# A change to a kernel

A Trainium2 kernel in raw Bass. Each change is traced through the code before it is run; then its result is given, and at the end why.

## The inputs

From the reference program:

~~~python
kernel_name = 'mk_prb_d1_jaxref_r4_af325e'
_drawn_inputs = setup_inputs
def setup_inputs(seed: int=0):
    np.random.seed(seed)
    _w = jnp.asarray
    def _L0_attn_setup():
        import jax, jax.numpy as jnp
        import numpy as np
        B, T, C = (4, 1024, 256)
        H = 16
        D = C // H
        W_SCALE = 0.02
        key = jax.random.key(seed)
        ks = jax.random.split(key, 9)
        inp = {'x': jax.random.normal(ks[0], (B, T, C), dtype=jnp.float32)}
        for i, nm in enumerate(['q', 'k', 'v', 'o']):
            inp[f'W{nm}'] = jax.random.normal(ks[1 + i], (C, C), dtype=jnp.float32) * W_SCALE
            inp[f'b{nm}'] = jnp.zeros((C,), dtype=jnp.float32)
        return inp
    _L0_attn_in = _L0_attn_setup()
    def _L0_ffn_setup():
        import jax, jax.numpy as jnp
        import numpy as np
        TOP_K = 2
        key = jax.random.key(seed)
        k1, k2, k3, k4 = jax.random.split(key, 4)
        B, T, D, F, E = (2, 256, 256, 512, 8)
        x = jax.random.normal(k1, (B, T, D), dtype=jnp.float32)
        Wg = jax.random.normal(k2, (D, E), dtype=jnp.float32) * 0.02
        W1 = jax.random.normal(k3, (E, D, F), dtype=jnp.float32) * 0.02
        W2 = jax.random.normal(k4, (E, F, D), dtype=jnp.float32) * 0.02
        return {'x': x, 'Wg': Wg, 'W1': W1, 'W2': W2}
    _L0_ffn_in = _L0_ffn_setup()
    _d = {'L0_attn_x': _L0_attn_in['x'], 'L0_attn_Wq': _L0_attn_in['Wq'], 'L0_attn_bq': _L0_attn_in['bq'], 'L0_attn_Wk': _L0_attn_in['Wk'], 'L0_attn_bk': _L0_attn_in['bk'], 'L0_attn_Wv': _L0_attn_in['Wv'], 'L0_attn_bv': _L0_attn_in['bv'], 'L0_attn_Wo': _L0_attn_in['Wo'], 'L0_attn_bo': _L0_attn_in['bo'], 'L0_ffn_Wg': _L0_ffn_in['Wg'], 'L0_ffn_W1': _L0_ffn_in['W1'], 'L0_ffn_W2': _L0_ffn_in['W2']}
    _x0 = _d['L0_attn_x']
    _d['L0_attn_x'] = jax.random.normal(jax.random.fold_in(jax.random.key(seed), 1), (4, 2048, 256), dtype=_x0.dtype)
    del _x0
    return _d
def setup_inputs(seed=0):
    import zlib
    import numpy as np
    out = dict(_drawn_inputs(seed))
    spreads = {'L0_attn_bq': (0.0, 2.0),
     'L0_attn_bk': (0.0, 2.0),
     'L0_attn_bv': (0.0, 0.1),
     'L0_attn_bo': (0.0, 0.1)}
    factors = {'L0_attn_Wq': 33.694, 'L0_attn_Wk': 23.467, 'L0_attn_Wv': 8.0}
    for name, (base, spread) in spreads.items():
        noise = np.random.default_rng([zlib.crc32(name.encode()), seed]).standard_normal(out[name].shape)
        drawn = base * np.exp(spread * noise) if base else spread * noise
        out[name] = jnp.asarray(drawn.astype(out[name].dtype))
    for name, factor in factors.items():
        out[name] = (out[name] * factor).astype(out[name].dtype)
    return out
~~~

## The kernel

This version passes the check below. Parts that the changes do not touch are left out, as marked.

~~~python
from contextlib import ExitStack
import concourse.bass as bass
from concourse import mybir
ALU = mybir.AluOpType
ACT = mybir.ActivationFunctionType
AX = mybir.AxisListType
F32 = mybir.dt.float32
F32R = mybir.dt.float32r
BF16 = mybir.dt.bfloat16
I32 = mybir.dt.int32
U32 = mybir.dt.uint32
P = 128
# ... lines 13 to 18 left out
BLOCK = 256
SUB = BLOCK // P
# ... lines 21 to 25 left out
QRING = 7
KRING = 3
XR = 3
TAIL = 10
FRONT_UNIT = 4
# ... lines 31 to 36 stand in the diff
    E, _, F = w1.shape
    HALVES = C // P
    D = C // HEADS
    GROUPS = B * T // GT
    GB = T // GT
    NT = GB * TILES
    TT = GROUPS * TILES
    UNITS = TT // UT
    FC = F // P
    FU = FC // 2
    PAIRS = CHOICES * B * T
    BLOCKS = (PAIRS - E) // BLOCK + E
    FRONT = BLOCK
    REGION = FRONT + B * T
# ... lines 51 to 54 left out
    assert E == TOP and FC == 4 and NT == 2 * UT and 4 * CHUNKS == TT and BLOCKS % STEP == STEP - 1
# ... lines 56 to 64 left out
    def broadcast(v):
        return v.rearrange("(a n) -> a n", a=1).to_broadcast([P, v.shape[0]])
    pairs_dram = nc.dram_tensor("rows_by_expert", (E * REGION, ROW), F32, kind="Internal").ap()
    ctx = ExitStack()
    with ctx:
        def sb(stack, name, shape, dt=F32):
            return stack.enter_context(nc.sbuf_tensor(name, shape, dt))
        def pb(stack, name, shape, dt=F32):
            return stack.enter_context(nc.psum_tensor(name, shape, dt))
        def sem(name):
            return ctx.enter_context(nc.semaphore(name))
        ident = sb(ctx, "ident", [P, P])
        w2s = sb(ctx, "w2s", [P, 2, E, FC, C], F32R)
        expert_of = sb(ctx, "expert_of", [P, BLOCKS], I32)
        row_of = sb(ctx, "row_of", [P, BLOCKS], I32)
        landed_by = sb(ctx, "landed_by", [P, BLOCKS], I32)
        done_rows = sb(ctx, "done_rows", [P, BLOCKS])
# ... lines 82 to 87 left out
        ones_all = sb(c, "ones_all", [P, P], F32R)
# ... lines 89 to 95 left out
        kvm = sb(c, "kvm", [P, HALVES, P])
        ms = sb(c, "ms", [P, 2, HALVES, C], F32R)
        chosen = sb(c, "chosen", [P, CHOICES, UT, E], BF16)
        either = sb(c, "either", [P, UT + 1, E], BF16)
        slot_base = sb(c, "slot_base", [P, E])
# ... lines 101 to 107 stand in the diff
        qs_last = sb(table, "qs_last", [P, 2, HALVES, GT], F32R)
        weighed_late = sb(table, "weighed_late", [P, TILES, C])
        pairs_f = sb(table, "pairs_f", [P, E])
        pairs_i = sb(table, "pairs_i", [P, E], I32)
        blocks_i = sb(table, "blocks_i", [P, E], I32)
        blocks_f = sb(table, "blocks_f", [P, E])
# ... lines 114 to 128 stand in the diff
        wkq = sb(a, "wkq", [P, 2, HALVES, KG + C], F32R)
        minus_half = sb(a, "minus_half", [P, TILES])
        xt = sb(a, "xt", [P, 2, TILES, C])
        stats = sb(a, "stats", [P, 2, TILES, 6])
        moments = sb(a, "moments", [P, 2, TILES, 2])
# ... lines 134 to 149 left out
        before = sb(a, "before", [P, P], BF16)
# ... lines 151 to 155 left out
        order = sb(a, "order", [P, SUB])
# ... lines 157 to 161 left out
        hts = sb(f, "hts", [P, 2, 2, FC, BLOCK], F32R)
        w1b = sb(f, "w1b", [P, 2, FU, HALVES, 2, BLOCK], F32R)
        w1raw = sb(f, "w1raw", [P, 2, HALVES, F])
        xg = sb(f, "xg", [P, 2, SUB, ROW])
        xgs = sb(f, "xgs", [P, 2, 2, HALVES, BLOCK], F32R)
# ... lines 167 to 182 left out
            with ExitStack() as stack:
                return [pb(stack, *s) for s in shapes]
        ps_t, ps_g, ps_kq, ps_o, ps_m = psums(
            ("ps_t", [P, HALVES, GT]), ("ps_g", [P, HALVES, GT]), ("ps_kq", [P, 2, GT]),
            ("ps_o", [P, 2, C]), ("ps_m", [P, GT]))
# ... lines 188 to 193 stand in the diff
        proj_raw, biases_in, late_raw, proj_summed, bias_made, proj_made, proj_hi, proj_split = (
            sem(n) for n in ("proj_raw", "biases_in", "late_raw", "proj_summed", "bias_made", "proj_made", "proj_hi",
                             "proj_split"))
        bo_in, bo_hi, bo_lo, bo_moved = sem("bo_in"), sem("bo_hi"), sem("bo_lo"), sem("bo_moved")
        ffn_raw, ffn_hi, ffn_split = [sem("ffn_raw0"), sem("ffn_raw1")], sem("ffn_hi"), sem("ffn_split")
        x_in = [sem("x_in0"), sem("x_in1")]
        stats_ready, moments_ready, mean_ready, var_ready, rstd_ready, shift_ready = (
            sem(n) for n in ("stats_ready", "moments_ready", "mean_ready", "var_ready", "rstd_ready", "shift_ready"))
        xn_ready, xn_turned, xn_hi, xn_split = sem("xn_ready"), sem("xn_turned"), sem("xn_hi"), sem("xn_split")
        zk_ready, kneg_ready, kpos_ready = sem("zk_ready"), sem("kneg_ready"), sem("kpos_ready")
        z_ready, negative_ready, positive_ready, exp_ready, kq_ready, logits_copied, kx_used = (
            sem(n) for n in ("z_ready", "negative_ready", "positive_ready", "exp_ready", "kq_ready", "logits_copied", "kx_used"))
        g_copied, kb_made, g_turned, gt_copied, kv_ready, ksum_copied, kv_biased, kv_masked, m_ready, m_hi, m_split = (
            sem(n) for n in ("g_copied", "kb_made", "g_turned", "gt_copied", "kv_ready", "ksum_copied", "kv_biased",
                             "kv_masked", "m_ready", "m_hi", "m_split"))
        q_weighed, den_summed, den_clipped, den_inverted, q_scaled, q_turned, q_hi, q_split, o_ready, o_added = (
            sem(n) for n in ("q_weighed", "den_summed", "den_clipped", "den_inverted", "q_scaled", "q_turned", "q_hi",
                             "q_split", "o_ready", "o_added"))
        xr_in, out_stored = [sem(f"xr_in{k}") for k in range(XR)], [sem(f"out_stored{k}") for k in range(XR)]
        late_in, late_weighed = [sem(f"late_in{k}") for k in range(LATE)], sem("late_weighed")
        top_found, top_apart, top_exp, top_at, at_copied, den_made, chosen_ready, either_ready = (
            sem(n) for n in ("top_found", "top_apart", "top_exp", "top_at", "at_copied", "den_made", "chosen_ready",
                             "either_ready"))
        share_ready, weights_made, combine_written, token_written = (
            sem(n) for n in ("share_ready", "weights_made", "combine_written", "token_written"))
        rank_ready, slot_made, base_moved, slot_picked, slot_summed, slots_ready, front_counted, front_made, front_summed, fronts_ready = (
            sem(n) for n in ("rank_ready", "slot_made", "base_moved", "slot_picked", "slot_summed", "slots_ready",
# ... lines 221 to 227 stand in the diff
        factor_ready, token_ready = sem("factor_ready"), sem("token_ready")
        h_ready, h_hi, h_split = sem("h_ready"), sem("h_hi"), sem("h_split")
        y_ready, y_scaled, added = sem("y_ready"), sem("y_scaled"), [sem("added0"), sem("added1")]
        pool_passed = sem("pool_passed")
# ... lines 232 to 239 left out
        def blocks(eng, body):
            body(0, STEP, False)
            body(1, STEP, False)
            with eng.Fori(2, BLOCKS // STEP) as p:
                body(p, STEP, False)
            body(BLOCKS // STEP, BLOCKS % STEP, True)
        SLOTS = TT + NT + 17
        CONSTS, ROUTE_CONSTS = 5, 14
        ADDS = 16 * SUB
# ... lines 249 to 254 left out
        def attention(x, what, after=0):
# ... lines 256 to 273 left out
        def a_ended(eng):
            eng.wait_ge(kx_used, TT)
            eng.wait_ge(kq_ready, TT)
            eng.wait_ge(logits_copied, TT)
# ... lines 278 to 313 left out
        def _(sp):
# ... lines 315 to 321 left out
            sp.dma_start(bo_raw[:, :], bo.rearrange("(a n) -> a n", a=1).to_broadcast([2, C])).then_inc(bo_in, 16)
# ... lines 323 to 387 left out
            for k, s in enumerate(added):
                sp.wait_ge(s, ADDS * ((BLOCKS - k + 1) // 2))
        @block.gpsimd
        def _(pool):
            pool.memset(ident[:, :], 0.0).then_inc(built, 1)
# ... lines 393 to 400 left out
            def inverse_deviation(n):
# ... lines 402 to 404 left out
                pool.tensor_scalar(var_eps[:, :], moments[:, k, :, 1], EPS, None, ALU.add).then_inc(var_ready, 1)
                wait(pool, shift_ready, n)
                pool.tensor_scalar(minus_mean[:, :], moments[:, k, :, 0], -1.0, None, ALU.mult).then_inc(mean_ready, 1)
# ... lines 408 to 412 left out
                pool.tensor_tensor(shift[:, k], minus_mean[:, :], rstd[:, k], ALU.mult).then_inc(shift_ready, 1)
# ... lines 414 to 416 left out
            pool.affine_select(out=by_head, in_=by_head, compare_op=ALU.is_ge, fill=0.0, base=0,
                               pattern=[[-D, P // D], [0, D]], channel_multiplier=1).then_inc(built2, 1)
            pool.memset(ones_all[:, :].bitcast(F32), 1.0).then_inc(route_consts, 1)
            inverse_deviation(1)
            pool.wait_ge(built2, 1)
            pool.affine_select(out=by_head, in_=by_head, compare_op=ALU.is_ge, fill=0.0, base=D - 1,
                               pattern=[[D, P // D], [0, D]], channel_multiplier=-1).then_inc(route_consts, 1)
            def count(tensor, pattern, s, base=0, channel=0):
                pool.iota(tensor, pattern=pattern, base=base, channel_multiplier=channel,
                          allow_small_or_imprecise_dtypes=True).then_inc(s, 1)
            pool.memset(xa[:, :, :, ONE:ONE + 1].rearrange("p k t a -> p (k t) a"), 1.0).then_inc(route_consts, 1)
            pool.memset(before[:, :], 1.0).then_inc(built, 1)
            pool.memset(ones[:, :], 1.0).then_inc(route_consts, 1)
            pool.memset(either[:, UT], 0.0).then_inc(route_consts, 1)
            pool.memset(expert_before[:, :, :], 1.0).then_inc(built, 1)
            pool.wait_ge(built, 4)
            pool.affine_select(out=before[:, :], in_=before[:, :], compare_op=ALU.is_gt, fill=0.0, base=0,
                               pattern=[[1, P]], channel_multiplier=-1).then_inc(route_consts, 1)
            pool.affine_select(out=expert_before[:, :, :], in_=expert_before[:, :, :], compare_op=ALU.is_gt, fill=0.0,
                               base=0, pattern=[[1, E], [-1, E]], channel_multiplier=0).then_inc(route_consts, 1)
            count(expert_iota[:, :], [[1, E]], route_consts)
            count(region_base[:, :], [[REGION, E]], route_consts, FRONT)
# ... lines 439 to 445 stand in the diff
            def name_tokens(w):
                if w >= UNIT_RING:
                    unit_sent(pool, w - UNIT_RING)
                pool.iota(unit_rows(w)[:, :, TOKEN].rearrange("p (g t) -> p g t", t=TILES), pattern=[[GT, 2], [1, TILES]],
                          base=2 * GT * w, channel_multiplier=TILES, allow_small_or_imprecise_dtypes=True).then_inc(token_written, 1)
            def send_list(w):
                return [(slot_u[:, w % 2, c, t:t + 1], t) for t in range(SUB if w == FRONT_UNIT else 0, UT) for c in range(CHOICES)]
            def send(w, part, parts):
# ... lines 454 to 460 left out
                for index, t in todo[part * size:(part + 1) * size]:
                    pool.indirect_dma_start(pairs_dram, bass.IndirectOffsetOnAxis(ap=index, axis=0),
                                            xa[:, (2 * w + t // TILES) % XRING, t % TILES, :], None
                                            ).then_inc(sent[w % UNIT_RING], 16)
            def send_pads(k):
                t, e = divmod(k, E)
                pool.wait_ge(fronts_ready, 1)
                pool.indirect_dma_start(pairs_dram, bass.IndirectOffsetOnAxis(ap=front_u[:, t, e:e + 1], axis=0),
# ... lines 469 to 482 left out
            pool.wait_ge(table_ready, 4)
            pool.wait_ge(ksum_copied, B)
            pool.wait_ge(kq_ready, TT)
            for g in range(POOL_WEIGHS, GROUPS):
                pool.wait_ge(den_summed, g)
                pool.tensor_tensor(weighed_late[:, :, :], query_rows(g), ksum[:, :].unsqueeze(1).to_broadcast([P, TILES, C]),
                                   ALU.mult).then_inc(late_weighed, 1)
            for k, s in enumerate(out_stored):
                pool.wait_ge(s, 16 * len(range(k, 2 * GROUPS, XR)))
            pool.wait_ge(table_ready, 4)
            def step(p, count, last):
                for k in range(count):
                    b = STEP * p + k
                    if isinstance(b, int) and b <= 2:
                        wait(pool, added[(b + 1) % 2], ADDS * min(b, 1))
# ... lines 498 to 500 left out
                    wait(pool, added[k % 2], ADDS * (2 * p + k // 2))
# ... lines 502 to 504 left out
                    for s in range(SUB):
                        pool.indirect_dma_start(out_tokens, bass.IndirectOffsetOnAxis(ap=token_u[:, k, s:s + 1], axis=0),
                                                ys[:, k, s], None, compute_op=ALU.add).then_inc(added[k % 2], 16)
            blocks(pool, step)
        @block.scalar
        def _(act):
# ... lines 511 to 526 left out
            def key_parts(i):
                act.wait_ge(zk_ready, i + 1)
                wait(act, kx_used, i - KRING + 1)
                nc.scalar.activation(key_row(i), ps_k[:, 0:C], ACT.Relu, scale=-1.0).then_inc(kneg_ready, 1)
                wait(act, kq_ready, i - 1)
                nc.scalar.activation(positive[:, i % 2, 0], ps_k[:, 0:C], ACT.Relu).then_inc(kpos_ready, 1)
# ... lines 533 to 538 left out
            def copy_logits(i):
                w = i // UT
                wait(act, top_at, UT * (w - 1))
                nc.scalar.copy(logits[:, w % 2, i % UT], ps_k[:, C:KG]).then_inc(logits_copied, 1)
            def exponential(i):
                act.wait_ge(kneg_ready, i + 1)
# ... lines 545 to 563 left out
            def leading_q(g):
                wait(act, o_ready, 2 * (g if g <= TAIL else g - 1))
                if g > TAIL:
                    act.wait_ge(z_ready, TT)
# ... lines 568 to 583 left out
            def load_first(b):
# ... lines 585 to 587 left out
                act.dma_start(xg[:, b], pairs_dram[bass.ds(r, BLOCK), :].rearrange("(p s) c -> p s c", s=SUB)).then_inc(xg_in[b], 16)
            for at in range(SLOTS):
# ... lines 590 to 592 left out
                if at == FIRST_LOADS:
                    act.wait_ge(table_ready, 4)
# ... lines 595 to 662 left out
        def _(dve):
# ... lines 664 to 717 left out
            def weights(w):
                dve.wait_ge(top_exp, w + 1)
                wait(dve, share_ready, 2 * w)
                nc.vector.tensor_scalar(gden[:, :], gexp[:, :], 1.0, None, ALU.add).then_inc(den_made, 1)
# ... lines 722 to 725 left out
                nc.vector.tensor_tensor(share[:, 1], share[:, 0], gexp[:, :], ALU.mult).then_inc(share_ready, 1)
                dve.wait_ge(share_ready, 2 * w + 2)
                wait(dve, slot_summed, w)
                for c in range(CHOICES):
                    nc.vector.tensor_tensor(weight[:, c], chosen[:, c], over_experts(share[:, c]), ALU.mult).then_inc(weights_made, 1)
# ... lines 731 to 735 left out
            def slots(w):
# ... lines 737 to 740 left out
                nc.vector.tensor_tensor(slot_if[:, :, :], ps_rank[:, 0:UT],
                                        slot_base[:, :].unsqueeze(1).to_broadcast([P, UT, E]), ALU.add).then_inc(slot_made, 1)
                if front:
                    nc.vector.tensor_tensor(front_past[:, :], slot_base[:, :], region_base[:, :], ALU.subtract).then_inc(front_counted, 1)
                    dve.wait_ge(front_counted, 1)
                    nc.vector.tensor_tensor(front_f[:, :, :], order[:, :].unsqueeze(2).to_broadcast([P, SUB, E]),
                                            front_past[:, :].unsqueeze(1).to_broadcast([P, SUB, E]), ALU.add).then_inc(front_counted, 1)
                dve.wait_ge(slot_made, w + 1)
                nc.vector.tensor_tensor(slot_base[:, :], slot_base[:, :], ps_rank[:, UT], ALU.add).then_inc(base_moved, 1)
                dve.wait_ge(combine_written, w + 1)
                wait(dve, slot_summed, w)
                for c in range(CHOICES):
                    nc.vector.tensor_tensor(slot_of[:, c], chosen[:, c], slot_if[:, :, :], ALU.mult).then_inc(slot_picked, 1)
                if front:
                    dve.wait_ge(front_counted, 2)
                    nc.vector.scalar_tensor_tensor(out=front_f[:, :, :], in0=either[:, 0:SUB], scalar=-1.0, in1=front_f[:, :, :],
                                                   op0=ALU.add, op1=ALU.mult).then_inc(front_made, 1)
                dve.wait_ge(slot_picked, CHOICES * (w + 1))
                wait(dve, slots_ready, w)
                nc.vector.tensor_reduce(out=slot_f[:, :, :], in_=slot_of[:, :, :, :], axis=AX.X, op=ALU.add).then_inc(slot_summed, 1)
                if front:
                    dve.wait_ge(front_made, 1)
                    nc.vector.tensor_tensor(front_f[:, :, :], front_f[:, :, :], slot_if[:, 0:SUB], ALU.add).then_inc(front_summed, 1)
# ... lines 764 to 770 left out
            def copy_sums(s):
# ... lines 772 to 776 left out
                nc.vector.tensor_copy(kb[:, :, :], gs[:, :, C:C + 1].to_broadcast([P, HALVES, P])).then_inc(kb_made, 1)
            def mask_kv(s):
# ... lines 779 to 783 left out
                for h in range(HALVES):
                    cols = slice(h * P, (h + 1) * P)
                    nc.vector.scalar_tensor_tensor(out=kvm[:, h], in0=ksum[:, cols], scalar=bv_c[:, h:h + 1], in1=ps_m[:, cols],
                                                   op0=ALU.mult, op1=ALU.add).then_inc(kv_biased, 1)
                dve.wait_ge(kv_biased, HALVES * (s + 1))
                nc.vector.tensor_tensor(kvm[:, :, :], kvm[:, :, :], head_mask[:, :].unsqueeze(1).to_broadcast([P, HALVES, P]),
                                        ALU.mult).then_inc(kv_masked, 1)
            def rest_of_m(s):
                dve.wait_ge(m_hi, s + 1)
                nc.vector.tensor_tensor(ms[:, LO], ps_m[:, :].rearrange("p (h n) -> p h n", h=HALVES), ms[:, HI].bitcast(F32),
                                        ALU.subtract).then_inc(m_split, 1)
            def weigh(g):
# ... lines 796 to 801 left out
                if g < POOL_WEIGHS:
                    nc.vector.tensor_tensor(by_ksum[:, :, :], query_rows(g), ksum[:, :].unsqueeze(1).to_broadcast([P, TILES, C]),
                                            ALU.mult).then_inc(q_weighed, 1)
# ... lines 805 to 808 left out
                nc.vector.tensor_reduce(out=den[:, :, :], in_=by_ksum[:, :, :].rearrange("p t (h d) -> p t h d", d=D),
                                        axis=AX.X, op=ALU.add).then_inc(den_summed, 1)
# ... lines 811 to 816 left out
            def scale(g):
                dve.wait_ge(den_inverted, g + 1)
                by_dim = query_rows(g).rearrange("p t (h d) -> p t h d", d=D)
                nc.vector.tensor_tensor(by_dim, by_dim, inv[:, :, :].unsqueeze(3).to_broadcast([P, TILES, HEADS, D]),
                                        ALU.mult).then_inc(q_scaled, 1)
# ... lines 822 to 827 left out
            def add_attention(g, pair):
# ... lines 829 to 835 left out
                nc.vector.tensor_tensor(part, out_bank(g, pair), part, ALU.add).then_inc(o_added, 1)
# ... lines 837 to 844 left out
            nc.vector.scalar_tensor_tensor(out=bias_left[:, 0:KG], in0=bias_row[:, 0:KG], scalar=1.0 / C, in1=ps_k[:, 0:KG],
                                           op0=ALU.mult, op1=ALU.subtract).then_inc(bias_made, 1)
            nc.vector.scalar_tensor_tensor(out=bias_left[:, KG:KG + C], in0=bias_row[:, KG:KG + C], scalar=1.0 / C,
                                           in1=ps_q[:, 0:C], op0=ALU.mult, op1=ALU.subtract).then_inc(bias_made, 1)
            dve.wait_ge(bias_made, 2)
            nc.vector.tensor_tensor(staged, staged, bias_left.unsqueeze(1).to_broadcast([P, HALVES, KG + C]),
                                    ALU.add).then_inc(proj_made, 1)
            rest_of_xn(0)
            dve.wait_ge(proj_hi, 1)
            nc.vector.tensor_tensor(wkq[:, LO], staged, wkq[:, HI].bitcast(F32), ALU.subtract).then_inc(proj_split, 1)
            dve.wait_ge(bo_hi, 1)
            nc.vector.tensor_tensor(bo_low[:, :], bo_raw[:, :], bo_both[0:2, :].bitcast(F32), ALU.subtract).then_inc(bo_lo, 1)
            tile_stats(2, range(TILES))
            tile_moments(2)
            def tables():
                steps = [0]
                def then(ins):
                    ins.then_inc(t_step, 1)
                    steps[0] += 1
                    return steps[0]
                dve.wait_ge(base_moved, UNITS)
                dve.wait_ge(z_ready, TT)
                nc_v = nc.vector
                counted = then(nc_v.tensor_tensor(pairs_f[:, :], slot_base[:, :], region_base[:, :], ALU.subtract))
                dve.wait_ge(t_step, counted)
                done = then(nc_v.tensor_scalar(pairs_i[:, :], pairs_f[:, :], float(BLOCK - 1), None, ALU.add))
                then(nc_v.tensor_copy(steps_of[:, 1, 0:1], pairs_f[:, 0:1]))
                then(nc_v.memset(steps_of[:, 0, 0:1], 0.0))
                then(nc_v.tensor_tensor(steps_of[:, 1, 1:E], pairs_f[:, 1:E], pairs_f[:, 0:E - 1], ALU.subtract))
                dve.wait_ge(t_step, done)
                done = then(nc_v.tensor_scalar(blocks_i[:, :], pairs_i[:, :], 8, None, ALU.logical_shift_right))
                dve.wait_ge(t_step, done)
                done = then(nc_v.tensor_copy(blocks_f[:, :], blocks_i[:, :]))
                dve.wait_ge(t_step, done)
                done = then(nc_v.tensor_tensor(blocks_of_before[:, :, :], expert_before[:, :, :],
                                               blocks_f[:, :].unsqueeze(1).to_broadcast([P, E, E]), ALU.mult))
                then(nc_v.tensor_copy(steps_of[:, 0, 1:E], blocks_f[:, 0:E - 1]))
# ... lines 882 to 917 stand in the diff
                w, u = unit(at)
                last_unit = w == UNITS - 1
                if at >= TT:
                    continue
                g = attention(at, REST)
# ... lines 923 to 961 left out
            def rest_of_xg(b, k):
                dve.wait_ge(xg_hi, b + 1)
                nc.vector.tensor_tensor(xgs[:, k % 2, LO], ps_x[:, k % 2], xgs[:, k % 2, HI].bitcast(F32), ALU.subtract
                                        ).then_inc(xg_split, 1)
            def rest_of_w1(b, k, u):
                dve.wait_ge(w1_hi, FU * b + u + 1)
                nc.vector.tensor_tensor(w1b[:, k % 2, u, :, LO], w1raw[:, k % 2, :, u * BLOCK:(u + 1) * BLOCK],
                                        w1b[:, k % 2, u, :, HI].bitcast(F32), ALU.subtract).then_inc(w1_split, 1)
            for at in range(TT, SLOTS):
                s, v = sequence_end(at)
                last, past = UNITS - 1, at - TT
                if past == 0:
                    key_query(TT - 1)
# ... lines 975 to 977 left out
                if past == 1:
# ... lines 979 to 984 left out
                if past == 2:
# ... lines 986 to 991 left out
                    invert(g)
                    scale(g)
                g = attention(at, ADD, 1)
                if g is not None:
# ... lines 996 to 1001 stand in the diff
                if g is not None:
                    weigh(g)
                if at == FIRST_TURN - 1:
                    for u in range(FU):
# ... lines 1006 to 1010 left out
            dve.wait_ge(table_ready, 4)
            attention_ended(dve)
            def prepare(b, k, p):
                e = dve.value_load(expert_of[0:1, bass.ds(b, 1)], min_val=0, max_val=E - 1)
                if not (isinstance(b, int) and b < STEP):
                    dve.wait_ge(y_scaled, SUB * (b - STEP + 1))
                    dve.wait_ge(added[k % 2], ADDS * (2 * p + k // 2 - 1))
                dve.wait_ge(xg_hi, b + 1)
                nc.vector.scalar_tensor_tensor(out=factor[:, k], in0=block_row[:, :], scalar=done_rows[:, bass.ds(b, 1)],
                                               in1=xg[:, k % 2, :, bass.ds(e + COMBINE, 1)].rearrange("p s a -> p (s a)"),
                                               op0=ALU.is_ge, op1=ALU.mult).then_inc(factor_ready, 1)
                nc.vector.tensor_copy(token_u[:, k], xg[:, k % 2, :, TOKEN]).then_inc(token_ready, 1)
            def rest_of_h(b, k, u):
                dve.wait_ge(h_hi, FU * b + u + 1)
                nc.vector.scalar_tensor_tensor(out=hts[:, k % 2, LO, 2 * u:2 * u + 2], in0=ps_h[:, k % 2, u], scalar=0.0,
                                               in1=hts[:, k % 2, HI, 2 * u:2 * u + 2].bitcast(F32),
                                               op0=ALU.max, op1=ALU.subtract).then_inc(h_split, 1)
            prepare(0, 0, 0)
            def step(p, count, last):
                for k in range(count):
                    b = STEP * p + k
                    more, first = not (last and k == count - 1), isinstance(p, int) and b == 0
# ... lines 1033 to 1044 left out
        def _(pe):
# ... lines 1046 to 1064 left out
            def keys_and_queries(i):
                wait(pe, kneg_ready, i)
                wait(pe, kpos_ready, i)
                wait(pe, logits_copied, i)
                project(i, ps_k[:, 0:KG], slice(0, KG)).then_inc(zk_ready, 1)
# ... lines 1070 to 1072 left out
            def sums(i):
# ... lines 1074 to 1076 left out
                if i == 0:
                    pe.wait_ge(route_consts, ROUTE_CONSTS)
# ... lines 1079 to 1108 left out
            def ranks(w):
                pe.wait_ge(route_consts, ROUTE_CONSTS)
# ... lines 1111 to 1117 left out
                for t in range(UT):
                    ins = nc.tensor.matmul(ps_rank[:, t + 1:UT + 1], ones[:, :],
                                           either[:, t].unsqueeze(1).to_broadcast([P, UT - t, E]),
                                           start=False, stop=t == UT - 1)
                ins.then_inc(rank_ready, 1)
            def turn_queries(g, at):
# ... lines 1124 to 1126 left out
                for h in range(HALVES):
                    for t in range(TILES):
                        ins = nc.tensor.transpose(ps_t[:, h, t * P:(t + 1) * P], query_rows(g)[:, t, h * P:(h + 1) * P], ident[:, :])
                    ins.then_inc(q_turned, 1)
            def output_projection(g, pair):
# ... lines 1132 to 1138 left out
                elif g == TAIL:
                    pe.wait_ge(positive_ready, TT)
                    pe.wait_ge(negative_ready, TT)
                else:
                    pe.wait_ge(o_added, 2 * g)
                bank, parts = out_bank(g, pair), query_parts(g)
                nc.tensor.matmul(bank, ones_all[:, :], bo_both[:, :].unsqueeze(1).to_broadcast([P, 2, C]), start=True, stop=False)
                for a_ in range(2):
                    cols = slice((2 * pair + a_) * P, (2 * pair + a_ + 1) * P)
                    for h in range(HALVES):
# ... lines 1149 to 1154 stand in the diff
                wait(pe, xg_split, b - 1)
                if isinstance(b, int):
                    pe.wait_ge(xg_in[k % 2], 16 * (b // 2 + 1))
                else:
                    pe.wait_ge(xg_in[k % 2], 16 * (2 * p + k // 2 + 1))
                for s in range(SUB):
                    for h in range(HALVES):
                        ins = nc.tensor.transpose(ps_x[:, k % 2, h, s * P:(s + 1) * P], xg[:, k % 2, s, h * P:(h + 1) * P], ident[:, :])
# ... lines 1163 to 1165 left out
            for ps, cols in ((ps_k[:, 0:KG], slice(0, KG)), (ps_q[:, 0:C], slice(KG, KG + C))):
# ... lines 1167 to 1169 left out
            turn(0)
            pe.wait_ge(proj_split, 1)
            for at in range(SLOTS):
                n, t = at // TILES, at % TILES
                s, v = sequence_end(at)
# ... lines 1175 to 1180 stand in the diff
                    if t == 0:
                        pe.wait_ge(xn_split, HALVES * (n + 1))
                    keys_and_queries(at)
                    if t == 0 and n + 1 < GROUPS:
                        turn(n + 1)
# ... lines 1186 to 1200 left out
                if LAG <= at < TT:
                    sums(at - LAG)
            pe.wait_ge(table_ready, 4)
# ... lines 1204 to 1215 left out
            def expert(b):
                return pe.value_load(expert_of[0:1, bass.ds(b, 1)], min_val=0, max_val=E - 1)
# ... lines 1218 to 1225 left out
            def step(p, count, last):
                for k in range(count):
# ... lines 1228 to 1234 left out
                    if not earlier:
                        attention_ended(pe)
                        pe.wait_ge(logits_copied, TT)
                        pe.wait_ge(kq_ready, TT)
# ... lines 1239 to 1262 left out
    args.append(nc.dram_tensor("out_0", x.shape, F32, kind="ExternalOutput").ap())
# ... lines 1264 to 1266 left out
~~~

## The check

Each version is built for the chip and then run in the instruction-level simulator with its race detector on. The run must end, and the outputs must be finite and agree with the reference within bounds. A version can fail by a data race, a semaphore race, a deadlock, NaN or inf, wrong values, a read of memory that it has not written, or a refusal by the build. The simulator fills memory that was never written with NaN and refuses most reads of bytes that still belong to an earlier tile. The race detector takes semaphore waits and drains, with what follows from them, as order. Queue order serves between TensorE's matmuls and transposes, except in the row-tile case below; on another engine it does not order a compute instruction's write after an earlier compute instruction's read, whatever the distance. It also counts as data races, when nothing orders them, two engines on one PSUM bank and 32-partition quadrant, reads included; two matmuls from different row tiles of one tiling mode into one bank and quadrant; and two Pool instructions in which different Q7 cores both read or both write the same 16 partitions, the cores being counted from each operand's start partition. A wait on an engine's compute instruction covers its earlier compute instructions. Most reads of SBUF or PSUM bytes last written under another tensor's name are refused, padding included.

## Change 1, to the kernel above

~~~diff
--- before.py
+++ after.py
@@ -31,6 +31,8 @@
 LATE = 4
 POOL_WEIGHS = 14
 HI, LO = 0, 1
+FIGURES = 4
+BEYOND = float(1 << 20)
 PASSES = ((HI, HI), (HI, LO), (LO, HI))
 def block_kernel(nc, x, wq, bq, wk, bk, wv, bv, wo, bo, wg, w1, w2, out):
     B, T, C = x.shape
@@ -101,7 +103,7 @@
         landed_base = sb(c, "landed_base", [P, BLOCKS - 1])
         region_base = sb(c, "region_base", [P, E])
         expert_before = sb(c, "expert_before", [P, E, E])
-        block_iota = sb(c, "block_iota", [P, BLOCKS])
+        block_of = sb(c, "block_of", [P, 1])
         weighed = sb(c, "weighed", [P, TILES, C])
         qs = sb(c, "qs", [P, 2, HALVES, GT], F32R)
         table = ExitStack()
@@ -114,15 +116,17 @@
         blocks_of_before = sb(table, "blocks_of_before", [P, E, E])
         start_block = sb(table, "start_block", [P, E])
         steps_of = sb(table, "steps_of", [P, 2, E])
-        apart = sb(table, "apart", [P, BLOCKS])
-        begun = sb(table, "begun", [P, BLOCKS, E])
-        begun_at = sb(table, "begun_at", [P, 2, BLOCKS, E])
-        expert_f = sb(table, "expert_f", [P, BLOCKS])
-        at_f = sb(table, "at_f", [P, 2, BLOCKS])
-        wanted = sb(table, "wanted", [P, BLOCKS])
-        window = sb(table, "window", [P, BLOCKS])
-        last_window = sb(table, "last_window", [P, BLOCKS])
-        row_f = sb(table, "row_f", [P, BLOCKS])
+        begun = sb(table, "begun", [P, E])
+        begun_at = sb(table, "begun_at", [P, 2, E])
+        at_f = sb(table, "at_f", [P, 2])
+        blocks_at_i = sb(table, "blocks_at_i", [P, 1], I32)
+        blocks_at_k = sb(table, "blocks_at_k", [P, 1], I32)
+        (expert_f, wanted, last_window, row_f, is_first, middle, blocks_at, window, close_by, is_spare, spare_by, spare_close, covered,
+         first_covered) = (sb(table, n, [P, 1]) for n in (
+             "expert_f", "wanted", "last_window", "row_f", "is_first", "middle", "blocks_at", "window", "close_by", "is_spare",
+             "spare_by", "spare_close", "covered", "first_covered"))
+        figures = sb(table, "figures", [P, FIGURES])
+        placed = sb(table, "placed", [P, FIGURES, BLOCKS])
         table.close()
         a = ExitStack()
         xns = sb(a, "xns", [P, 2, 2, HALVES, GT], F32R)
@@ -188,6 +192,7 @@
         ps_x, ps_h, ps_y = psums(
             ("ps_x", [P, 2, HALVES, BLOCK]), ("ps_h", [P, 2, FU, 2, BLOCK]), ("ps_y", [P, 2, SUB, C]))
         ps_k, ps_q = ps_kq[:, 0], ps_kq[:, 1]
+        ps_figures = ps_k[:, 0:FIGURES * BLOCKS].rearrange("p (f b) -> p f b", b=BLOCKS)
         ps_rank = ps_m[:, 0:(UT + 1) * E].rearrange("p (t e) -> p t e", e=E)
         built, built2, consts_ready, route_consts, table_consts = (
             sem(n) for n in ("built", "built2", "consts_ready", "route_consts", "table_consts"))
@@ -221,7 +226,8 @@
                              "front_counted", "front_made", "front_summed", "fronts_ready"))
         sent = [sem(f"sent{k}") for k in range(XRING // 2)]
         pads_sent = sem("pads_sent")
-        t_step, table_ready = sem("t_step"), sem("table_ready")
+        t_step, figures_placed, figures_spread, table_ready = (
+            sem(n) for n in ("t_step", "figures_placed", "figures_spread", "table_ready"))
         w1_in, xg_in = [sem("w1_in0"), sem("w1_in1")], [sem("xg_in0"), sem("xg_in1")]
         w1_hi, w1_split = sem("w1_hi"), sem("w1_split")
         xg_turned, xg_hi, xg_split = sem("xg_turned"), sem("xg_hi"), sem("xg_split")
@@ -439,7 +445,7 @@
             count(slot_base[:, :], [[REGION, E]], route_consts, FRONT)
             count(order[:, :], [[P, SUB]], route_consts, 1, 1)
             count(block_row[:, :], [[1, SUB]], route_consts, 0, SUB)
-            count(block_iota[:, :], [[1, BLOCKS]], route_consts)
+            count(block_of[:, :], [[0, 1]], route_consts, 0, 1)
             count(landed_base[:, :].rearrange("p (j k) -> p j k", k=2), [[ADDS, (BLOCKS - 1) // 2], [0, 2]], route_consts)
             inverse_deviation(2)
             pool.wait_ge(route_consts, ROUTE_CONSTS)
@@ -882,36 +888,68 @@
                 dve.wait_ge(t_step, done)
                 done = then(nc_v.tensor_reduce(out=start_block[:, :], in_=blocks_of_before[:, :, :], axis=AX.X, op=ALU.add))
                 dve.wait_ge(t_step, done)
-                done = then(nc_v.tensor_tensor(begun[:, :, :], block_iota[:, :].unsqueeze(2).to_broadcast([P, BLOCKS, E]),
-                                               start_block[:, :].unsqueeze(1).to_broadcast([P, BLOCKS, E]), ALU.is_ge))
+                done = then(nc_v.tensor_tensor(begun[:, :], block_of[:, :].to_broadcast([P, E]), start_block[:, :], ALU.is_ge))
                 dve.wait_ge(t_step, done)
-                for v in range(2):
-                    done = then(nc_v.tensor_tensor(begun_at[:, v], begun[:, :, :],
-                                                   steps_of[:, v].unsqueeze(1).to_broadcast([P, BLOCKS, E]), ALU.mult))
-                at_expert = then(nc_v.tensor_reduce(out=expert_f[:, :], in_=begun[:, :, :], axis=AX.X, op=ALU.add))
+                done = then(nc_v.tensor_tensor(begun_at[:, :, :], begun[:, :].unsqueeze(1).to_broadcast([P, 2, E]), steps_of[:, :, :],
+                                               ALU.mult))
+                at_expert = then(nc_v.tensor_reduce(out=expert_f[:, :], in_=begun[:, :], axis=AX.X, op=ALU.add))
                 dve.wait_ge(t_step, done)
-                done = then(nc_v.tensor_reduce(out=at_f[:, :, :], in_=begun_at[:, :, :, :], axis=AX.X, op=ALU.add))
+                done = then(nc_v.tensor_reduce(out=at_f[:, :], in_=begun_at[:, :, :], axis=AX.X, op=ALU.add))
+                begun_by, rows_at = at_f[:, 0:1], at_f[:, 1:2]
                 dve.wait_ge(t_step, at_expert)
-                nc_v.tensor_scalar(expert_of[:, :], expert_f[:, :], -1.0, None, ALU.add).then_inc(table_ready, 1)
-                then(nc_v.tensor_tensor(apart[:, 1:BLOCKS], expert_f[:, 1:BLOCKS], expert_f[:, 0:BLOCKS - 1], ALU.not_equal))
-                in_region = then(nc_v.tensor_scalar(row_f[:, :], expert_f[:, :], float(REGION), float(FRONT - REGION),
-                                                    ALU.mult, ALU.add))
+                then(nc_v.tensor_scalar(figures[:, 0:1], expert_f[:, :], -1.0, None, ALU.add))
+                then(nc_v.tensor_scalar(row_f[:, :], expert_f[:, :], float(REGION), float(FRONT - REGION), ALU.mult, ALU.add))
                 dve.wait_ge(t_step, done)
-                then(nc_v.tensor_tensor(wanted[:, :], block_iota[:, :], at_f[:, 0], ALU.subtract))
-                done = then(nc_v.tensor_scalar(last_window[:, :], at_f[:, 1], -float(BLOCK), None, ALU.add))
+                at_count = then(nc_v.tensor_scalar(blocks_at_i[:, :], rows_at, float(BLOCK - 1), None, ALU.add))
+                at_wanted = then(nc_v.tensor_tensor(wanted[:, :], block_of[:, :], begun_by, ALU.subtract))
+                then(nc_v.tensor_scalar(last_window[:, :], rows_at, -float(BLOCK), None, ALU.add))
+                dve.wait_ge(t_step, at_count)
+                at_count = then(nc_v.tensor_scalar(blocks_at_k[:, :], blocks_at_i[:, :], 8, None, ALU.logical_shift_right))
+                dve.wait_ge(t_step, at_wanted)
+                then(nc_v.tensor_scalar(is_first[:, :], wanted[:, :], 0.0, None, ALU.is_equal))
+                at_middle = then(nc_v.tensor_scalar(middle[:, :], wanted[:, :], float(BLOCK), -float(BLOCK), ALU.mult, ALU.add))
+                dve.wait_ge(t_step, at_count)
+                at_count = then(nc_v.tensor_copy(blocks_at[:, :], blocks_at_k[:, :]))
+                dve.wait_ge(t_step, at_middle)
+                at_window = then(nc_v.scalar_tensor_tensor(out=window[:, :], in0=is_first[:, :], scalar=BEYOND, in1=middle[:, :],
+                                                           op0=ALU.mult, op1=ALU.add))
+                then(nc_v.scalar_tensor_tensor(out=close_by[:, :], in0=last_window[:, :], scalar=float(BLOCK), in1=is_first[:, :],
+                                               op0=ALU.is_le, op1=ALU.max))
+                dve.wait_ge(t_step, at_count)
+                at_spare = then(nc_v.tensor_tensor(is_spare[:, :], wanted[:, :], blocks_at[:, :], ALU.is_ge))
+                at_covered = then(nc_v.scalar_tensor_tensor(out=covered[:, :], in0=blocks_at[:, :], scalar=float(BLOCK), in1=rows_at,
+                                                            op0=ALU.mult, op1=ALU.subtract))
+                dve.wait_ge(t_step, at_spare)
+                at_spare = then(nc_v.scalar_tensor_tensor(out=spare_by[:, :], in0=blocks_at[:, :], scalar=-1.0, in1=is_spare[:, :],
+                                                          op0=ALU.add, op1=ALU.mult))
+                dve.wait_ge(t_step, max(at_window, at_spare))
+                at_window = then(nc_v.scalar_tensor_tensor(out=window[:, :], in0=spare_by[:, :], scalar=-float(BLOCK),
+                                                           in1=window[:, :], op0=ALU.mult, op1=ALU.add))
+                dve.wait_ge(t_step, at_window)
+                at_close = then(nc_v.scalar_tensor_tensor(out=spare_close[:, :], in0=window[:, :], scalar=float(BLOCK),
+                                                          in1=last_window[:, :], op0=ALU.add, op1=ALU.is_ge))
+                at_window = then(nc_v.tensor_tensor(window[:, :], window[:, :], last_window[:, :], ALU.min))
+                dve.wait_ge(t_step, at_close)
+                at_close = then(nc_v.tensor_tensor(spare_close[:, :], spare_close[:, :], is_spare[:, :], ALU.mult))
+                dve.wait_ge(t_step, at_covered)
+                at_covered = then(nc_v.tensor_tensor(first_covered[:, :], covered[:, :], is_first[:, :], ALU.mult))
+                dve.wait_ge(t_step, at_close)
+                then(nc_v.tensor_tensor(figures[:, 3:4], close_by[:, :], spare_close[:, :], ALU.max))
+                dve.wait_ge(t_step, at_window)
+                then(nc_v.tensor_tensor(figures[:, 1:2], window[:, :], row_f[:, :], ALU.add))
+                dve.wait_ge(t_step, at_covered)
+                done = then(nc_v.scalar_tensor_tensor(out=figures[:, 2:3], in0=is_spare[:, :], scalar=float(BLOCK),
+                                                      in1=first_covered[:, :], op0=ALU.mult, op1=ALU.max))
                 dve.wait_ge(t_step, done)
-                done = then(nc_v.scalar_tensor_tensor(out=window[:, :], in0=wanted[:, :], scalar=float(BLOCK),
-                                                      in1=last_window[:, :], op0=ALU.mult, op1=ALU.min))
-                dve.wait_ge(t_step, max(done, in_region))
-                nc_v.tensor_tensor(row_of[:, :], row_f[:, :], window[:, :], ALU.add).then_inc(table_ready, 1)
-                nc_v.scalar_tensor_tensor(out=done_rows[:, :], in0=wanted[:, :], scalar=float(BLOCK), in1=window[:, :],
-                                          op0=ALU.mult, op1=ALU.subtract).then_inc(table_ready, 1)
-                dve.wait_ge(table_ready, 3)
-                done = then(nc_v.scalar_tensor_tensor(out=apart[:, 1:BLOCKS], in0=done_rows[:, 1:BLOCKS], scalar=1.0,
-                                                      in1=apart[:, 1:BLOCKS], op0=ALU.is_ge, op1=ALU.max))
-                dve.wait_ge(t_step, done)
-                nc_v.scalar_tensor_tensor(out=landed_by[:, 1:BLOCKS], in0=apart[:, 1:BLOCKS], scalar=float(ADDS),
-                                          in1=landed_base[:, :], op0=ALU.mult, op1=ALU.add).then_inc(table_ready, 1)
+                nc_v.tensor_tensor(placed[:, :, :], ident[:, 0:BLOCKS].unsqueeze(1).to_broadcast([P, FIGURES, BLOCKS]),
+                                   figures[:, :].unsqueeze(2).to_broadcast([P, FIGURES, BLOCKS]), ALU.mult).then_inc(figures_placed, 1)
+            def write_tables():
+                dve.wait_ge(figures_spread, 1)
+                nc.vector.tensor_copy(expert_of[:, :], ps_figures[:, 0]).then_inc(table_ready, 1)
+                nc.vector.tensor_copy(row_of[:, :], ps_figures[:, 1]).then_inc(table_ready, 1)
+                nc.vector.tensor_copy(done_rows[:, :], ps_figures[:, 2]).then_inc(table_ready, 1)
+                nc.vector.scalar_tensor_tensor(out=landed_by[:, 1:BLOCKS], in0=ps_figures[:, 3, 1:BLOCKS], scalar=float(ADDS),
+                                               in1=landed_base[:, :], op0=ALU.mult, op1=ALU.add).then_inc(table_ready, 1)
             for at in range(SLOTS):
                 n, t = at // TILES, at % TILES
                 s, v = sequence_end(at)
@@ -996,6 +1034,8 @@
                     add_attention(g, 1)
                 if past == 1:
                     tables()
+                if past == 4:
+                    write_tables()
                 if v == 13 and s == B - 1:
                     rest_of_m(s)
                 g = attention(at, WEIGH)
@@ -1149,6 +1189,13 @@
                         ins = product(bank[:, a_], lambda j: parts[:, j, h, cols], lambda j: ms[:, j, h],
                                       False, a_ == 1 and h == HALVES - 1)
                 ins.then_inc(o_ready, 1)
+            def spread_figures():
+                pe.wait_ge(logits_copied, TT)
+                pe.wait_ge(kneg_ready, TT)
+                pe.wait_ge(kpos_ready, TT)
+                pe.wait_ge(figures_placed, 1)
+                nc.tensor.matmul(ps_k[:, 0:FIGURES * BLOCKS], ones_all[:, :].bitcast(F32), placed[:, :, :].rearrange("p f b -> p (f b)"),
+                                 start=True, stop=True).then_inc(figures_spread, 1)
             def turn_gathered(b, k, p):
                 if isinstance(b, int) and b == 0:
                     pe.wait_ge(q_split, HALVES * GROUPS)
@@ -1175,6 +1222,8 @@
                 w, u = unit(at)
                 if at >= TT and at - LAG < TT:
                     sums(at - LAG)
+                if at == TT + 2:
+                    spread_figures()
                 if at in (FIRST_TURN, FIRST_TURN + 2):
                     turn_gathered((at - FIRST_TURN) // 2, (at - FIRST_TURN) // 2, 0)
                 if at < TT:
~~~

### Trace

1. Hunks in order.
   - `FIGURES = 4` and `BEYOND` are added.
   - `block_iota [P, BLOCKS]` becomes `block_of [P, 1]`.
   - The `table` stack loses its per-block arrays and gains `[P, 1]` columns, `figures` and `placed [P, 4, BLOCKS]`.
   - `ps_figures` is a view of `ps_k`.
   - Semaphores `figures_placed` and `figures_spread` are added.
   - The Pool iota changes shape.
   - `tables()` is rewritten with one block per partition, and `write_tables()` is new.
   - DVE calls `write_tables()` at `past == 4`.
   - PE gets `spread_figures()`, called at `TT + 2`.

2. Sizes. B*T is 8192, so PAIRS is 16384 and BLOCKS = 16376 // 256 + 8 = 71. `NT == 2 * UT`, with a unit spanning two groups, gives GB = 4, GT = 512, TILES = 4, UT = 8 and TT = 64. The matmul output is 4 * 71 = 284 fp32 columns, inside the 512 of `ps_k` and inside one bank. `ident[:, 0:BLOCKS]` takes 71 of 128 columns. The shapes are legal.

3. Does the spread give the right number on every partition? `placed[p, f, b]` is `ident[p, b] * figures[p, f]`. An all-ones stationary operand sums over p, so each output partition holds figure f of block b. Partitions 71 to 127 contribute a finite value times 0. Both operands are fp32 (`ones_all` is bitcast, `placed` is F32), and the largest value is near 8 * 8448 = 67584, below 2^24. `ones_all` is written by Pool's memset under that name, counted in `route_consts`, which PE waits for in `sums(0)` and `ranks`. This closes.

4. Is the new block order arithmetically right?
   - For 600 rows: n = 3 and last_window = 344.
   - wanted = 0: window = 2^20 - 256, and the min makes it 344; covered = 768 - 600 = 168, so rows 512 to 599 count.
   - wanted = 1 and 2: windows 0 and 256, covered 0. The union is 0 to 599, each row once.
   - wanted = 3 (spare): spare_by = 2, window = 512 - 512 = 0, covered 256, so `block_row >= 256` is never true and nothing is added.
   - For 100 rows: last_window = -156 and covered = 156, as the old formula gave.
   - An empty last expert: window = 2^20 - 256 + 256, and the min gives -256, as before. Values hold.

5. Does `landed_by` still order overlapping scatters? First blocks have `is_first` = 1. Block wanted = 1 at window 0 overlaps the last window only if last_window < 256, and `is_le` 256 covers that. A spare at window 0 follows window 256(n-2), which overlaps only for n <= 2, where last_window <= 256. A clamped spare has 256j + 256 >= last_window, so `spare_close` is 1. Earlier blocks of the same parity are covered by `wait(pool, added[k % 2], ...)`, printed unchanged. This holds.

6. PSUM bank of `ps_k`. Before the matmul, PE waits for `logits_copied`, `kneg_ready` and `kpos_ready` at TT, which are the three ScalarE reads per tile printed in `key_parts` and `copy_logits`. DVE reads after `figures_spread`. The expert phase on PE starts after `table_ready` 4, whose last increment is DVE's last read of the bank. The body of `out_bank` is left out; `output_projection` at TAIL waits for `positive_ready` and `negative_ready`, which points at `ps_q` rather than `ps_k`.

7. Slots. DVE runs `tables()` at TT + 1, PE multiplies at TT + 2 and DVE reads at TT + 4. Could this be a cycle? It needs PE's last `ranks` issued before slot TT + 2's spread, and ScalarE's `FIRST_LOADS` not too early. Both lines are left out, so no cycle can be shown from the printed code.

8. SBUF reuse. `table` shares its start with `a`. The table tensors after `qs_last` (8192 B) and `weighed_late` (4096 B) now need under 3 KiB, so unless the unseen lines add more they stay inside the 16384 B of `xns`. PE reads it last, and `dve.wait_ge(z_ready, TT)` precedes the chain. `placed` is read by PE before `figures_spread`, hence before `table_ready` 4. This is ordered.

9. The `t_step` chain, instruction by instruction. The Trainium skill (the Vector engine page) states that DVE's drain does not make a same-engine read-after-write safe, so each dependent read needs a wait.
   - `begun`, `begun_at`, `expert_f` and `at_f` are each waited for. `steps_of` is earlier than the waited `start_block`.
   - `blocks_at_i`: `at_count`. `wanted`: `at_wanted`. `is_first` and `middle`: `at_middle`, which is also later than `last_window`.
   - `blocks_at`: `at_count`. `is_spare`: `at_spare`. `window`: `max(at_window, at_spare)`, then `at_window` again.
   - `covered`, `close_by` and `row_f` are all earlier than the waited ticks. The three `figures` columns, and column 0 before them, precede the final `done`.
   Reads after writes all close.

10. Now writes after reads on the same queue. `window` is written three times. The first rewrite reads and writes `window` in one instruction, after a wait for its producer; no other instruction had read it. Next comes
   `at_close = then(scalar_tensor_tensor(out=spare_close, in0=window[:, :], ...))`
   followed directly by
   `at_window = then(tensor_tensor(window[:, :], window[:, :], last_window[:, :], ALU.min))`.
   The first reads `window`; the second overwrites the same 4 bytes per partition. The last wait before both is `dve.wait_ge(t_step, at_window)` with the old value, one below the tick of `spare_close`. `dve.wait_ge(t_step, at_close)` comes only after the min.

11. Is there any order between the two? They are on VectorE, and the check takes no queue order there for a write after an earlier read. No drain stands between them, and no other engine's semaphore intervenes. The surrounding code does wait in this situation: `slots` has `dve.wait_ge(slot_made, w + 1)` before rewriting `slot_base`. The pair is therefore unordered on every run.

12. Remaining in-place writes. `spare_close *= is_spare` comes after the `at_close` wait. `slot_base` is not written here. `figures` columns are disjoint and written once. No second instance appears.

13. Weighing. The arithmetic, PSUM order and read-after-write waits hold. The unseen slot constants leave a small chance of deadlock. The unguarded overwrite of `window` after its read by `spare_close` is certain on every schedule, so the forecast is a data race reported on VectorE within `tables()`.

Verdict before the run: it fails with a data race (chance of passing: 7 in 100).

### Result

The version passed the check.

## Why change 1 passed

A near version failed with a data race:

~~~text
RaceCondition: Single-core race (core 0)
READ(out_0) without proper synchronization with prior op WRITE(out_0) that updates added0 to 1104, but this READ only waited on added0 >= 1088. Both are SDMA packets (numbered per (queue, engine) ring, over the whole run, in the order their producers registered them): prior is packet #276 on SWDGE queue 0 (qPoolDynamic) engine 0; current is packet #278 on SWDGE queue 0 (qPoolDynamic) engine 0: same ring (engine 0), but no packet from #276 up to (not including) #278 carries DMB, and a bit on the later packet itself orders nothing before it. Remedy: DMB on the earlier packet (or one between them [cut]
[cut]
~~~

From that version to this one (the hunks that bear on the fault; one other is left out):

~~~diff
--- before.py
+++ after.py
@@ -917,13 +917,23 @@
                                                op0=ALU.is_le, op1=ALU.max))
                 dve.wait_ge(t_step, at_count)
-                then(nc_v.tensor_tensor(is_spare[:, :], wanted[:, :], blocks_at[:, :], ALU.is_ge))
-                then(nc_v.tensor_tensor(is_next_spare[:, :], wanted[:, :], blocks_at[:, :], ALU.is_equal))
+                at_spare = then(nc_v.tensor_tensor(is_spare[:, :], wanted[:, :], blocks_at[:, :], ALU.is_ge))
                 at_covered = then(nc_v.scalar_tensor_tensor(out=covered[:, :], in0=blocks_at[:, :], scalar=float(BLOCK), in1=rows_at,
                                                             op0=ALU.mult, op1=ALU.subtract))
+                dve.wait_ge(t_step, at_spare)
+                at_spare = then(nc_v.scalar_tensor_tensor(out=spare_by[:, :], in0=blocks_at[:, :], scalar=-1.0, in1=is_spare[:, :],
+                                                          op0=ALU.add, op1=ALU.mult))
+                dve.wait_ge(t_step, max(at_window, at_spare))
+                at_window = then(nc_v.scalar_tensor_tensor(out=window[:, :], in0=spare_by[:, :], scalar=-float(BLOCK),
+                                                           in1=window[:, :], op0=ALU.mult, op1=ALU.add))
                 dve.wait_ge(t_step, at_window)
+                at_close = then(nc_v.scalar_tensor_tensor(out=spare_close[:, :], in0=window[:, :], scalar=float(BLOCK),
+                                                          in1=last_window[:, :], op0=ALU.add, op1=ALU.is_ge))
                 at_window = then(nc_v.tensor_tensor(window[:, :], window[:, :], last_window[:, :], ALU.min))
+                dve.wait_ge(t_step, at_close)
+                at_close = then(nc_v.tensor_tensor(spare_close[:, :], spare_close[:, :], is_spare[:, :], ALU.mult))
                 dve.wait_ge(t_step, at_covered)
                 at_covered = then(nc_v.tensor_tensor(first_covered[:, :], covered[:, :], is_first[:, :], ALU.mult))
-                then(nc_v.tensor_tensor(figures[:, 3:4], close_by[:, :], is_next_spare[:, :], ALU.max))
+                dve.wait_ge(t_step, at_close)
+                then(nc_v.tensor_tensor(figures[:, 3:4], close_by[:, :], spare_close[:, :], ALU.max))
                 dve.wait_ge(t_step, at_window)
                 then(nc_v.tensor_tensor(figures[:, 1:2], window[:, :], row_f[:, :], ALU.add))
~~~

The easiest place to break is scatter order in `out_0` among the last expert's spare blocks. A block waits on the other parity's semaphore for `landed_by`, which is `landed_base` plus `ADDS` where `figures[:, 3:4]` is 1.

Besides `close_by`, which is 1 for first blocks and where `last_window` is at most 256, the near version closed only `is_next_spare` (`wanted` equal to `blocks_at`). Later spares were all cut by `min` to `last_window`, hence the same rows, and where `last_window` is above 256 they had no closing flag.

The message fits. With `ADDS` 32, 1088 is 34 blocks on `added0`, and 1104 is the first scatter of the 35th, block 68. The reader is likely block 69, whose base is 1088 with nothing added. A zero factor does not help, since the accumulating DMA still reads and writes its row. The DMA skill page says to wait for the earlier one's semaphore.

Here `spare_by` places spare j at 256j, so unclamped neighbours are disjoint. `spare_close` (`window + BLOCK >= last_window`, times `is_spare`) flags clamped spares, and a first spare when at most two blocks precede it.

The run also accepted the `min` into `window` straight after `spare_close` reads it. No printed line or message explains that against the stated checker rule.

The trace in hindsight. Step 13 went wrong; steps 10 and 11 describe the lines correctly. It took `tensor_tensor(window[:, :], window[:, :], last_window[:, :], ALU.min)` right after the read by `spare_close` as a certain report. The missing wait is real, and the stated checker rule supports the suspicion, but the run reported nothing. A certain report is therefore refuted as a forecast of this checker, though the pair is unordered, and the printed text does not show why.

For the chip, the skill pages give VectorE a strict FIFO. Their measured same-engine hazard is a read after a write, which is not this pair, so step 13's ranking lacked support there.

Step 5 reached the right lines, and its conditions hold on recount. It did not state the case of two successive spares, which `spare_by` and `spare_close` exist to handle and on which the near version failed. Step 4's windows recount correctly.

To carry over. When padding blocks accumulate by DMA with zero factors, compare the rows of each consecutive pair, spare after spare included, and check that an overlap raises the wait, because a zero addend still reads and writes its row.
